# A change to a kernel

A Trainium2 kernel in Tile. Each change is traced through the code before it is run; then its result is given, and at the end why.

## The inputs

From the reference program:

~~~python
kernel_name = 'mk_adj_resnorm_d2_adj_512_70ba11'
def setup_inputs(seed: int = 0):
    np.random.seed(seed)
    _w = jnp.asarray
    def _rec_inputs():
        import jax
        import jax.numpy as jnp
        _gk = jax.random.key(seed)
        x = -0.0005207 + 1.001 * jax.random.normal(jax.random.fold_in(_gk, 1), (64, 256, 512), jnp.float32)
        _a = jax.random.bernoulli(jax.random.fold_in(_gk, 2), 0.0625, (64, 256, 256))
        _a = jnp.logical_or(_a, jnp.eye(256, dtype=bool))
        _af = _a.astype(jnp.float32)
        adj = _af
        _nm = jnp.ones((64, 256), dtype=bool)
        nodemask = _nm
        return x, adj, nodemask
    x, adj, nodemask = _rec_inputs()
    def _L0_gnn_setup():
        import jax, jax.numpy as jnp
        import numpy as np
        N = 4096
        F_IN = 512
        UNITS = 64
        HEADS = 8
        NEG_BIG = -10000000000.0
        key = jax.random.key(seed)
        ks = jax.random.split(key, 7)
        X = jax.random.normal(ks[0], (1, N, F_IN), dtype=jnp.float32)
        A = (jax.random.uniform(ks[1], (1, N, N)) < 0.008).astype(jnp.float32)
        A = jnp.maximum(A, jnp.eye(N, dtype=jnp.float32)[None])
        glorot = lambda k, shp: jax.random.uniform(k, shp, jnp.float32, -1.0, 1.0) * jnp.sqrt(6.0 / (shp[-2] + shp[-1]))
        W = glorot(ks[2], (HEADS, F_IN, UNITS))
        b = jnp.zeros((HEADS, UNITS), dtype=jnp.float32)
        a_self = glorot(ks[3], (HEADS, UNITS, 1))[..., 0]
        a_neigh = glorot(ks[4], (HEADS, UNITS, 1))[..., 0]
        return {'X': X, 'A': A, 'W': W, 'b': b, 'a_self': a_self, 'a_neigh': a_neigh}
    _L0_gnn_all = _L0_gnn_setup()
    _L0_gnn_in = {k: v for k, v in _L0_gnn_all.items() if k in ('W', 'b', 'a_self', 'a_neigh', )}
    del _L0_gnn_all
    def _L1_gnn_setup():
        import jax, jax.numpy as jnp
        import numpy as np
        HEADS = 8
        DIM_HEAD = 64
        LA = 0.33
        LD = 0.33
        LG = 0.33
        key = jax.random.key(seed)
        ks = jax.random.split(key, 6)
        B, N, D = (4, 1024, 512)
        inner = HEADS * DIM_HEAD
        x = jax.random.normal(ks[0], (B, N, D), jnp.float32)
        mask = jax.random.uniform(ks[1], (B, N)) < 0.9
        adjacency_mat = (jax.random.uniform(ks[2], (B, N, N)) < 0.05).astype(jnp.float32)
        distance_mat = jax.random.uniform(ks[3], (B, N, N), jnp.float32) * 5.0
        W_qkv = jax.random.normal(ks[4], (D, inner * 3), jnp.float32) * 0.02
        W_out = jax.random.normal(ks[5], (inner, D), jnp.float32) * 0.02
        b_out = jnp.zeros((D,), jnp.float32)
        return {'x': x, 'mask': mask, 'adjacency_mat': adjacency_mat, 'distance_mat': distance_mat, 'W_qkv': W_qkv, 'W_out': W_out, 'b_out': b_out}
    _L1_gnn_all = _L1_gnn_setup()
    _L1_gnn_in = {k: v for k, v in _L1_gnn_all.items() if k in ('W_qkv', 'W_out', 'b_out', )}
    del _L1_gnn_all
    return {
        "x": x,
        "adj": adj,
        "nodemask": nodemask,
        "L0_gnn_W": _L0_gnn_in["W"],
        "L0_gnn_b": _L0_gnn_in["b"],
        "L0_gnn_a_self": _L0_gnn_in["a_self"],
        "L0_gnn_a_neigh": _L0_gnn_in["a_neigh"],
        "L1_gnn_W_qkv": _L1_gnn_in["W_qkv"],
        "L1_gnn_W_out": _L1_gnn_in["W_out"],
        "L1_gnn_b_out": _L1_gnn_in["b_out"],
    }
~~~

## The kernel

This version passes the check below.

~~~python
from contextlib import ExitStack
import concourse.bass as bass
import concourse.tile as tile
from concourse import mybir
from concourse.masks import make_identity
from concourse._compat import with_exitstack
FT = mybir.dt.float32
U8 = mybir.dt.uint8
AF = mybir.ActivationFunctionType
ALU = mybir.AluOpType
AX = mybir.AxisListType
@with_exitstack
def kernel_body(
    ctx: ExitStack,
    tc: tile.TileContext,
    x: bass.AP,
    adj: bass.AP,
    nodemask: bass.AP,
    w0: bass.AP,
    b0: bass.AP,
    a_self: bass.AP,
    a_neigh: bass.AP,
    w_qkv: bass.AP,
    w_out: bass.AP,
    b_out: bass.AP,
    out: bass.AP,
):
    nc = tc.nc
    P = 128
    NB, N, F = x.shape
    H, _, U = w0.shape
    T = N // P
    C = F // P
    HG = H // 2
    UA = U + 1
    NEG = 1e10
    HIDE = 2.0**100
    TINY = 1e-30
    LA = 0.33
    L_BOTH = 0.33
    EPS = 1e-5
    consts = ctx.enter_context(tc.tile_pool(name="consts", bufs=1))
    io = ctx.enter_context(tc.tile_pool(name="io", bufs=3))
    work = ctx.enter_context(tc.tile_pool(name="work", bufs=2))
    small = ctx.enter_context(tc.tile_pool(name="small", bufs=4))
    dram = ctx.enter_context(
        tc.tile_pool(name="dram", bufs=3, space=bass.MemoryType.DRAM)
    )
    psum = ctx.enter_context(
        tc.tile_pool(name="psum", bufs=2, space=bass.MemoryType.PSUM)
    )
    def ps_tile(shape, name):
        return psum.tile(shape, FT, tag="mm", name=name, bufs=4)
    matmul = nc.tensor.matmul
    def transpose(dst, src):
        nc.tensor.transpose(dst, src, ident[: src.shape[0], : src.shape[0]])
    traced, last = set(), {}
    def in_order():
        new = []
        for ins in reversed(nc.cur_bb.bb.instructions):
            if ins.name in traced:
                break
            traced.add(ins.name)
            new.append(ins)
        for ins in reversed(new):
            if ins.engine in last:
                tc.add_manual_dep(
                    ins,
                    last[ins.engine],
                    mybir.DependencyInfo(
                        mybir.DependencyClass.NoSync, mybir.DependencyReason.DATA
                    ),
                    reason="order of the source",
                )
            last[ins.engine] = ins.name
    X, XB, ADJB, MROW = {}, {}, {}, {}
    B = 32
    Q = P // B
    def load_blocks(dst, src):
        for q in range(Q):
            nc.sync.dma_start(
                dst[q * B : (q + 1) * B],
                src.rearrange("(k r) (c q s) -> q r c k s", r=B, q=Q, s=B)[q],
            )
    def transpose_blocks(dst, src):
        nc.vector.transpose(
            dst.rearrange("p c n -> p (c n)"), src.rearrange("p c k s -> p (c k s)")
        )
    def load(b):
        if b > 0:
            XB[b] = io.tile([P, C, N // B, B], FT, tag="xb", name=f"xb_{b}", bufs=2)
            load_blocks(XB[b], x[b])
        ADJB[b] = io.tile([P, T, N // B, B], FT, tag="adj", name=f"adj_{b}", bufs=2)
        load_blocks(ADJB[b], adj[b])
        MROW[b] = io.tile([P, N], U8, tag="mask", name=f"mask_{b}", bufs=4)
        nc.sync.dma_start(MROW[b], nodemask[b].partition_broadcast(P))
    def load_rows(b):
        X[b] = io.tile([P, T, F], FT, tag="x", name=f"x_{b}", bufs=2)
        nc.sync.dma_start(X[b], x[b].rearrange("(t p) f -> p t f", p=P))
    load_rows(0)
    w0_sb = consts.tile([P, C, H, U], FT, name="w0_sb")
    a_bc = consts.tile([P, 2, F], FT, name="a_bc")
    mask_sb = io.tile([NB, N], U8, tag="mask", name="mask_sb", bufs=4)
    for c in range(C):
        nc.sync.dma_start(
            w0_sb[:, c], w0[:, c * P : (c + 1) * P, :].rearrange("h p u -> p h u")
        )
        if c == 0:
            nc.sync.dma_start(mask_sb, nodemask)
            for k, a in enumerate((a_self, a_neigh)):
                nc.sync.dma_start(
                    a_bc[:, k], a.rearrange("h u -> (h u)").partition_broadcast(P)
                )
    b0_bc = consts.tile([P, F], FT, name="b0_bc")
    nc.sync.dma_start(b0_bc, b0.rearrange("h u -> (h u)").partition_broadcast(P))
    load(0)
    if NB > 1:
        load(1)
    wqkv_sb = consts.tile([P, C, 3, H, U], FT, name="wqkv_sb")
    bo_bc = consts.tile([P, F], FT, name="bo_bc")
    wo_sb = consts.tile([P, C, F], FT, name="wo_sb")
    ident = consts.tile([P, P], FT, name="ident")
    make_identity(nc, ident)
    eps = consts.tile([P, 1], FT, name="eps")
    nc.vector.memset(eps, EPS)
    neg = consts.tile([P, 1], FT, name="neg")
    nc.vector.memset(neg, -NEG)
    ones = consts.tile([P, P // 4], FT, name="ones")
    nc.vector.memset(ones, 1.0 / LA)
    mhalf = consts.tile([P, T], FT, name="mhalf")
    nc.vector.memset(mhalf, -0.5)
    maskf = work.tile([NB, N], FT, tag="adjT", name="maskf", bufs=1)
    nc.vector.tensor_copy(maskf, mask_sb)
    pm = ps_tile([P, T, NB], "pm")
    for t in range(T):
        transpose(pm[:, t, :], maskf[:, t * P : (t + 1) * P])
    hide = consts.tile([P, T, NB], FT, name="hide")
    nc.vector.tensor_scalar(hide, pm, -1.0, HIDE, op0=ALU.add, op1=ALU.mult)
    m33 = consts.tile([P, T, NB], FT, name="m33")
    nc.vector.tensor_scalar_mul(m33, pm, L_BOTH)
    maskz = work.tile([NB, N], FT, tag="far", name="maskz", bufs=1)
    nc.vector.transpose(maskz, maskf)
    rowmask = consts.tile([P, NB // B, N // B, B], FT, name="rowmask")
    for g in range(NB // B):
        for k in range(Q):
            nc.sync.dma_start(
                rowmask[k * B : (k + 1) * B, g].rearrange("p i b -> p (i b)"),
                maskz[g * B : (g + 1) * B, :],
            )
    def load_weights1():
        for s in range(3):
            for c in range(C):
                nc.sync.dma_start(
                    wqkv_sb[:, c, s],
                    w_qkv[c * P : (c + 1) * P, :].rearrange(
                        "p (h s u) -> p s h u", s=3, u=U
                    )[:, s],
                )
        nc.sync.dma_start(bo_bc, b_out.partition_broadcast(P))
        nc.sync.dma_start(wo_sb, w_out.rearrange("(c p) f -> p c f", p=P))
        for c in range(C):
            nc.vector.tensor_scalar_mul(wqkv_sb[:, c, 0], wqkv_sb[:, c, 0], U**-0.5)
    def weighted(g, t, weights, v, b, what):
        av = ps_tile([P, HG, UA], f"av_{what}_{b}_{g}_{t}")
        for k in range(HG):
            h = g * HG + k
            for j in range(T):
                matmul(
                    av[:, k, :],
                    weights[h][:, j, t * P : (t + 1) * P],
                    v[:, j, h, :],
                    start=(j == 0),
                    stop=(j == T - 1),
                )
        return av
    def layernorm(dst, src, b, what):
        mv = small.tile([P, T, 2], FT, tag="mv", name=f"mv_{what}_{b}")
        for t in range(T):
            st = small.tile([P, 6], FT, tag="st", name=f"st_{what}_{b}_{t}")
            nc.vector.bn_stats(st, src[:, t, :])
            nc.vector.bn_aggr(mv[:, t, :], st)
        rstd = small.tile([P, T], FT, tag="rstd", name=f"rstd_{what}_{b}")
        nc.gpsimd.tensor_scalar_add(rstd, mv[:, :, 1], EPS)
        nc.gpsimd.tensor_tensor(rstd, rstd, mhalf, op=ALU.pow)
        def apply():
            shift = small.tile([P, T], FT, tag="shift", name=f"shift_{what}_{b}")
            nc.vector.scalar_tensor_tensor(
                shift, mv[:, :, 0], -1.0, rstd, op0=ALU.mult, op1=ALU.mult
            )
            for t in range(T):
                nc.scalar.activation(
                    dst[:, t, :],
                    src[:, t, :],
                    AF.Identity,
                    bias=shift[:, t : t + 1],
                    scale=rstd[:, t : t + 1],
                )
        return apply
    V0, GB, CCOL, AT, CT = {}, {}, {}, {}, {}
    def proj0(b):
        xT = work.tile([P, C, N], FT, tag="xT", name=f"xT_{b}")
        feat = work.tile([P, T, H, U], FT, tag="feat", name=f"feat_{b}", bufs=1)
        V0[b] = work.tile([P, T, H, UA], FT, tag="v0", name=f"v0_{b}", bufs=1)
        GB[b] = work.tile([P, H, N + 1], FT, tag="gb", name=f"gb_{b}", bufs=1)
        ecol = small.tile([P, T, 2, H], FT, tag="ecol", name=f"ecol_{b}", bufs=2)
        CCOL[b] = small.tile([P, T, H], FT, tag="ccol", name=f"ccol_{b}", bufs=2)
        wcol = small.tile([P, T, H], FT, tag="wcol", name=f"wcol_{b}", bufs=2)
        pa = work.tile([P, T, N], FT, tag="adjT", name=f"adjT_{b}", bufs=1)
        def adjacency():
            AT[b] = work.tile([P, T, N], FT, tag="at", name=f"at_{b}", bufs=1)
            CT[b] = work.tile([P, T, N], FT, tag="ct", name=f"ct_{b}", bufs=3)
            far = work.tile([P, T, N], FT, tag="far", name=f"far_{b}", bufs=1)
            nc.scalar.activation(far, pa, AF.Exp, scale=-1.0)
            nc.scalar.activation(AT[b], pa, AF.Exp, bias=neg, scale=NEG)
            nc.vector.tensor_add(CT[b], pa, far)
            mrow = small.tile([P, N], FT, tag="mf", name=f"mf_{b}", bufs=1)
            nc.gpsimd.tensor_copy(mrow, MROW[b])
            for j in range(T):
                nc.vector.scalar_tensor_tensor(
                    CT[b][:, j, :],
                    CT[b][:, j, :],
                    m33[:, j, b : b + 1],
                    mrow,
                    op0=ALU.mult,
                    op1=ALU.mult,
                )
            even = work.tile([P, N], FT, tag="far", name=f"even_{b}", bufs=1)
            nc.gpsimd.tensor_scalar(
                even, mrow, -LA / N, LA / N, op0=ALU.mult, op1=ALU.add
            )
            for j in range(T):
                nc.gpsimd.tensor_add(CT[b][:, j, :], CT[b][:, j, :], even)
        def from_rows():
            for t in range(T):
                pt = ps_tile([P, C, P], f"pt_{b}_{t}")
                for c in range(C):
                    transpose(pt[:, c, :], X[b][:, t, c * P : (c + 1) * P])
                nc.scalar.copy(xT[:, :, t * P : (t + 1) * P], pt)
        def rows():
            pr = ps_tile([H, 2, N], f"pr_{b}")
            for s in range(2):
                for t in range(T):
                    transpose(pr[:, s, t * P : (t + 1) * P], ecol[:, t, s, :])
            grow = small.tile([H, N + 1], FT, tag="grow", name=f"grow_{b}", bufs=1)
            nb = small.tile([H, 1], FT, tag="nb", name=f"nb_{b}", bufs=2)
            nc.vector.tensor_reduce(grow[:, N : N + 1], pr[:, 1, :], AX.X, ALU.max)
            nc.vector.tensor_scalar_mul(nb, grow[:, N : N + 1], -0.8)
            nc.scalar.activation(
                grow[:, :N], pr[:, 0, :], AF.Exp, bias=nb, scale=-0.8
            )
            nc.vector.tensor_scalar(
                grow[:, :N], grow[:, :N], 1.0, TINY, op0=ALU.min, op1=ALU.max
            )
            gs = dram.tile([H, N + 1], FT, tag="gs", name=f"gs_{b}")
            nc.sync.dma_start(gs, grow)
            nc.sync.dma_start(
                GB[b].rearrange("p h n -> p (h n)"),
                gs.rearrange("h n -> (h n)").partition_broadcast(P),
            )
        def columns():
            nd = small.tile([P, T, H], FT, tag="nd", name=f"nd_{b}", bufs=2)
            nc.vector.tensor_sub(
                nd,
                ecol[:, :, 1, :],
                GB[b][:, :, N].unsqueeze(1).to_broadcast([P, T, H]),
            )
            nc.scalar.activation(CCOL[b], nd, AF.Exp, scale=0.8)
            nc.scalar.activation(wcol, nd, AF.Exp, scale=0.2)
        def features(t):
            pf = ps_tile([P, F], f"pf_{b}_{t}")
            for c in range(C):
                matmul(
                    pf,
                    xT[:, c, t * P : (t + 1) * P],
                    w0_sb[:, c].rearrange("p h u -> p (h u)"),
                    start=(c == 0),
                    stop=(c == C - 1),
                )
            nc.vector.tensor_add(feat[:, t].rearrange("p h u -> p (h u)"), pf, b0_bc)
            prod = work.tile([P, 2, F], FT, tag="prod", name=f"prod_{b}_{t}", bufs=1)
            nc.vector.tensor_mul(prod, pf.unsqueeze(1).to_broadcast([P, 2, F]), a_bc)
            nc.vector.tensor_reduce(
                ecol[:, t],
                prod.rearrange("p s (h u) -> p s h u", u=U),
                AX.X,
                ALU.add,
            )
        def scaled(t):
            nc.gpsimd.tensor_mul(
                V0[b][:, t, :, :U],
                feat[:, t],
                wcol[:, t, :].unsqueeze(2).to_broadcast([P, H, U]),
            )
            nc.gpsimd.tensor_copy(V0[b][:, t, :, U], wcol[:, t, :])
        return dict(
            xT=lambda: transpose_blocks(xT, XB[b]),
            xT_rows=from_rows,
            aT=lambda: transpose_blocks(pa, ADJB[b]),
            rows=rows,
            columns=columns,
            adjacency=adjacency,
            features=features,
            scaled=scaled,
        )
    X1, NORM = {}, {}
    def attend0(b):
        o = work.tile([P, T, F], FT, tag="o", name=f"o0_{b}", bufs=1)
        pT = {}
        def weights(h):
            pT[h] = work.tile([P, T, N], FT, tag="pT", name=f"pT_{b}_{h}", bufs=8)
            for j in range(T):
                nc.vector.scalar_tensor_tensor(
                    pT[h][:, j, :],
                    GB[b][:, h, :N],
                    CCOL[b][:, j, h : h + 1],
                    AT[b][:, j, :],
                    op0=ALU.max,
                    op1=ALU.mult,
                )
        def values(g, t):
            av = weighted(g, t, pT, V0[b], b, "h0")
            rec = small.tile([P, HG], FT, tag="rec", name=f"rec0_{b}_{g}_{t}")
            nc.vector.reciprocal(rec, av[:, :, U])
            s = slice(g * HG * U, (g + 1) * HG * U)
            nc.vector.tensor_mul(
                o[:, t, s].rearrange("p (h u) -> p h u", u=U),
                av[:, :, :U],
                rec.unsqueeze(2).to_broadcast([P, HG, U]),
            )
        def end():
            X1[b] = io.tile([P, T, F], FT, tag="x1", name=f"x1_{b}", bufs=3)
            for t in range(T):
                nc.vector.scalar_tensor_tensor(
                    o[:, t, :], o[:, t, :], 0.0, X[b][:, t, :], op0=ALU.max, op1=ALU.add
                )
            NORM["l0", b] = layernorm(X1[b], o, b, "l0")
            X.pop(b)
        return dict(
            weights=weights, values=values, end=end, norm=lambda: NORM.pop(("l0", b))()
        )
    QK, V1 = {}, {}
    def proj1(b):
        hT = work.tile([P, C, N], FT, tag="xT", name=f"hT_{b}")
        QK[b] = work.tile([P, HG, 2, N], FT, tag="qk", name=f"qk_{b}", bufs=1)
        V1[b] = work.tile([P, T, H, U], FT, tag="v1", name=f"v1_{b}")
        hb = io.tile([P, C, N // B, B], FT, tag="hb", name=f"hb_{b}", bufs=1)
        hs = dram.tile([N, F], FT, tag="hs", name=f"hs_{b}")
        def rows_to_blocks():
            nc.sync.dma_start(hs.rearrange("(t p) f -> p t f", p=P), X1[b])
            load_blocks(hb, hs)
        def qk(g):
            pq = ps_tile([P, 2, N], f"pq_{b}_{g}")
            for s in range(2):
                for c in range(C):
                    matmul(
                        pq[:, s, :],
                        wqkv_sb[:, c, s, 2 * g : 2 * g + 2, :].rearrange(
                            "p h u -> p (h u)"
                        ),
                        hT[:, c, :],
                        start=(c == 0),
                        stop=(c == C - 1),
                    )
            nc.scalar.copy(QK[b][:, g], pq)
        def values(t):
            pv = ps_tile([P, F], f"pv_{b}_{t}")
            for c in range(C):
                matmul(
                    pv,
                    hT[:, c, t * P : (t + 1) * P],
                    wqkv_sb[:, c, 2].rearrange("p h u -> p (h u)"),
                    start=(c == 0),
                    stop=(c == C - 1),
                )
            nc.scalar.copy(V1[b][:, t].rearrange("p h u -> p (h u)"), pv)
        return dict(
            blocks=rows_to_blocks,
            hT=lambda: transpose_blocks(hT, hb),
            qk=qk,
            values=values,
        )
    PROBS, REC = {}, {}
    def softmax1(b):
        PROBS[b] = [
            work.tile([P, 2, T, N], FT, tag="p", name=f"p_{b}_{g}", bufs=4)
            for g in range(HG)
        ]
        both = {}
        def scores(g):
            pz = psum.tile([P, 2, T, N], FT, tag="sc", name=f"pz_{b}_{g}", bufs=2)
            for j in range(T):
                for r in range(2):
                    rows = slice(r * U, (r + 1) * U)
                    matmul(
                        pz[:, r, j, :],
                        QK[b][rows, g, 1, j * P : (j + 1) * P],
                        QK[b][rows, g, 0, :],
                        start=True,
                        stop=True,
                    )
            p = PROBS[b][g]
            for j in range(T):
                nc.scalar.activation(
                    p[:, :, j, :], pz[:, :, j, :], AF.Exp, bias=hide[:, j, b : b + 1]
                )
            both[g] = work.tile([P, 2, N], FT, tag="both", name=f"both_{b}_{g}", bufs=4)
            nc.vector.scalar_tensor_tensor(
                both[g], p[:, :, 0, :], TINY, p[:, :, 1, :], op0=ALU.add, op1=ALU.add
            )
        def sums(pd, g):
            for r in range(2):
                k = 2 * (g % 2) + r
                matmul(
                    pd[k * 32 : (k + 1) * 32, g // 2, :],
                    ones,
                    both[g][:, r, :],
                    start=True,
                    stop=True,
                    tile_position=(0, 32 * k),
                )
        PD = {}
        def row_sums():
            pd = ps_tile([P, 2, N], f"pd_{b}")
            for g in range(HG):
                sums(pd, g)
            PD[0] = pd
        def invert():
            K = 2 * N // B
            zd = work.tile([P, K, B], FT, tag="far", name=f"zd_{b}", bufs=1)
            nc.vector.transpose(
                zd.rearrange("p k s -> p (k s)"), PD[0].rearrange("p g n -> p (g n)")
            )
            inv = small.tile([P, K], FT, tag="inv", name=f"inv_{b}", bufs=2)
            nc.vector.reciprocal(inv, zd[:, :, 0])
            nc.vector.tensor_mul(
                inv.rearrange("p (g i) -> p g i", g=2),
                inv.rearrange("p (g i) -> p g i", g=2),
                rowmask[:, b // B, :, b % B].unsqueeze(1).to_broadcast([P, 2, N // B]),
            )
            nc.vector.tensor_copy(zd, inv.unsqueeze(2).to_broadcast([P, K, B]))
            rec = work.tile([P, 2, N], FT, tag="rec1", name=f"rec1_{b}", bufs=1)
            nc.vector.transpose(
                rec.rearrange("p g n -> p (g n)"), zd.rearrange("p k s -> p (k s)")
            )
            REC[b] = work.tile([P, 4, 2, N], FT, tag="rb", name=f"rb_{b}", bufs=1)
            rs = dram.tile([4, 2, N], FT, tag="rs", name=f"rs_{b}")
            nc.sync.dma_start(rs, rec[0:P:32])
            nc.sync.dma_start(
                REC[b].rearrange("p k g n -> p (k g n)"),
                rs.rearrange("k g n -> (k g n)").partition_broadcast(P),
            )
        return dict(scores=scores, sums=row_sums, invert=invert)
    def attend1(b):
        oT = work.tile([P, C, N], FT, tag="oT", name=f"oT_{b}", bufs=1)
        av = {}
        def weights(g):
            p, k = PROBS[b][g], 2 * (g % 2)
            nc.vector.tensor_mul(
                p,
                p,
                REC[b][:, k : k + 2, g // 2, :]
                .unsqueeze(2)
                .to_broadcast([P, 2, T, N]),
            )
            nc.vector.tensor_add(
                p, p, CT[b].unsqueeze(1).to_broadcast([P, 2, T, N])
            )
        def values(g):
            if g % 2 == 0:
                av[0] = ps_tile([P, 2, N], f"av1_{b}_{g}")
            for j in range(T):
                for r in range(2):
                    matmul(
                        av[0][r * U : (r + 1) * U, g % 2, :],
                        V1[b][:, j, 2 * g + r, :],
                        PROBS[b][g][:, r, j, :],
                        start=(j == 0),
                        stop=(j == T - 1),
                    )
            if g % 2 == 1:
                nc.scalar.copy(oT[:, g - 1 : g + 1, :], av[0])
        def residual():
            for t in range(T):
                nc.gpsimd.tensor_add(X1[b][:, t, :], X1[b][:, t, :], bo_bc)
        def project(t):
            po = ps_tile([P, F], f"po_{b}_{t}")
            for c in range(C):
                matmul(
                    po,
                    oT[:, c, t * P : (t + 1) * P],
                    wo_sb[:, c, :],
                    start=(c == 0),
                    stop=(c == C - 1),
                )
            nc.vector.tensor_add(X1[b][:, t, :], po, X1[b][:, t, :])
        def end():
            NORM["l1", b] = layernorm(X1[b], X1[b], b, "l1")
        def store():
            NORM.pop(("l1", b))()
            nc.sync.dma_start(out[b].rearrange("(t p) f -> p t f", p=P), X1[b])
        return dict(
            weights=weights, residual=residual, values=values, project=project, end=end, store=store
        )
    stages = dict(
        proj0=proj0, attend0=attend0, proj1=proj1, softmax1=softmax1, attend1=attend1
    )
    S = {}
    def do(stage, b, step, *args):
        if 0 <= b < NB:
            if (stage, b) not in S:
                S[stage, b] = stages[stage](b)
            S[stage, b][step](*args)
            in_order()
    def start():
        do("proj0", 0, "xT_rows")
        do("proj0", 0, "features", 0)
        do("proj0", 0, "features", 1)
        do("proj0", 0, "rows")
        do("proj0", 0, "aT")
        do("proj0", 0, "adjacency")
        do("proj0", 0, "columns")
        for t in range(T):
            do("proj0", 0, "scaled", t)
    def attention0_beside_projections1(b):
        do("proj1", b - 1, "qk", 0)
        if b + 2 < NB:
            load(b + 2)
        if b + 1 < NB:
            load_rows(b + 1)
        do("attend1", b - 3, "end")
        if b > 0:
            do("proj0", b, "columns")
            for t in range(T):
                do("proj0", b, "scaled", t)
        do("proj1", b - 1, "qk", 1)
        for h in range(H):
            do("attend0", b, "weights", h)
            if h == 0:
                do("attend1", b - 3, "store")
        do("proj1", b - 1, "qk", 2)
        do("attend1", b - 2, "weights", 0)
        do("attend0", b, "values", 0, 0)
        do("proj1", b - 1, "qk", 3)
        do("attend0", b, "values", 0, 1)
        do("attend1", b - 2, "weights", 1)
        do("proj1", b - 1, "values", 0)
        do("attend0", b, "values", 1, 0)
        do("proj0", b + 1, "xT")
        do("attend1", b - 2, "weights", 2)
        do("proj0", b + 1, "features", 0)
        do("attend1", b - 2, "weights", 3)
        do("attend0", b, "values", 1, 1)
        do("attend0", b, "end")
        do("proj0", b + 1, "aT")
        do("attend0", b, "norm")
        do("proj1", b, "blocks")
        do("attend1", b - 2, "residual")
        do("proj1", b - 1, "values", 1)
    def attention1_beside_projections0(b):
        for g in range(HG):
            do("attend1", b - 2, "values", g)
        do("proj0", b + 1, "adjacency")
        do("softmax1", b - 1, "scores", 0)
        do("softmax1", b - 1, "scores", 1)
        do("proj0", b + 1, "features", 1)
        do("softmax1", b - 1, "scores", 2)
        do("softmax1", b - 1, "scores", 3)
        do("attend1", b - 2, "project", 0)
        do("proj0", b + 1, "rows")
        do("proj1", b, "hT")
        do("attend1", b - 2, "project", 1)
        do("softmax1", b - 1, "sums")
        do("softmax1", b - 1, "invert")
    def end():
        b = NB - 1
        do("proj1", b, "qk", 0)
        do("attend1", b - 2, "end")
        do("attend1", b - 2, "store")
        do("proj1", b, "qk", 1)
        for g in range(HG):
            do("attend1", b - 1, "weights", g)
        do("proj1", b, "qk", 2)
        do("proj1", b, "qk", 3)
        for g in range(HG):
            do("attend1", b - 1, "values", g)
        do("softmax1", b, "scores", 0)
        do("softmax1", b, "scores", 1)
        do("proj1", b, "values", 0)
        do("softmax1", b, "scores", 2)
        do("softmax1", b, "scores", 3)
        do("attend1", b - 1, "residual")
        do("attend1", b, "residual")
        do("proj1", b, "values", 1)
        do("softmax1", b, "sums")
        do("softmax1", b, "invert")
        do("attend1", b - 1, "project", 0)
        do("attend1", b - 1, "project", 1)
        do("attend1", b - 1, "end")
        do("attend1", b - 1, "store")
        for g in range(HG):
            do("attend1", b, "weights", g)
            do("attend1", b, "values", g)
        do("attend1", b, "project", 0)
        do("attend1", b, "project", 1)
        do("attend1", b, "end")
        do("attend1", b, "store")
    in_order()
    start()
    load_weights1()
    in_order()
    for b in range(NB):
        attention0_beside_projections1(b)
        attention1_beside_projections0(b)
    end()
_INS = [
    "x",
    "adj",
    "nodemask",
    "L0_gnn_W",
    "L0_gnn_b",
    "L0_gnn_a_self",
    "L0_gnn_a_neigh",
    "L1_gnn_W_qkv",
    "L1_gnn_W_out",
    "L1_gnn_b_out",
]
def kernel(**inputs):
    import numpy as _np
    import concourse.bacc as _bacc
    import concourse.tile as _tile
    from concourse import mybir as _mybir
    from concourse.bass_utils import run_bass_kernel_spmd as _run
    nc = _bacc.Bacc("TRN2", target_bir_lowering=False, num_devices=1)
    arrays, args = {}, []
    for name in _INS:
        a = _np.ascontiguousarray(inputs[name])
        if a.dtype == _np.bool_:
            a = a.view(_np.uint8)
        arrays[f"in_{name}_dram"] = a
        args.append(
            nc.dram_tensor(
                f"in_{name}_dram",
                a.shape,
                _mybir.dt.from_np(a.dtype),
                kind="ExternalInput",
            ).ap()
        )
    args.append(
        nc.dram_tensor(
            "out_0_dram", inputs["x"].shape, _mybir.dt.float32, kind="ExternalOutput"
        ).ap()
    )
    with _tile.TileContext(nc) as tc:
        kernel_body(tc, *args)
    r = _run(nc, [arrays], core_ids=[0])
    return r.results[0]["out_0_dram"]
~~~

## The check

Each version is built for the chip and then run in the instruction-level simulator with its race detector on. The run must end, and the outputs must be finite and agree with the reference within bounds. A version can fail by a data race, a semaphore race, a deadlock, NaN or inf, wrong values, a read of memory that it has not written, or a refusal by the build. The simulator fills memory that was never written with NaN and refuses most reads of bytes that still belong to an earlier tile. Tile gives a tile its slot at its first write; tiles of one tag take their slots in the order in which the code first writes them, while other ready work may be reordered; a deadlock over slots is found when the kernel is built.

## Change 1, to the kernel above

~~~diff
--- before.py
+++ after.py
@@ -33,6 +33,7 @@
     C = F // P
     HG = H // 2
     UA = U + 1
+    UX = U + 2
     NEG = 1e10
     HIDE = 2.0**100
     TINY = 1e-30
@@ -98,24 +99,27 @@
         X[b] = io.tile([P, T, F], FT, tag="x", name=f"x_{b}", bufs=2)
         nc.sync.dma_start(X[b], x[b].rearrange("(t p) f -> p t f", p=P))
     load_rows(0)
-    w0_sb = consts.tile([P, C, H, U], FT, name="w0_sb")
-    a_bc = consts.tile([P, 2, F], FT, name="a_bc")
+    w0_sb = consts.tile([P, C, H, UX], FT, name="w0_sb")
+    a_bc = io.tile([P, 2, H, U], FT, tag="x1", name="a_bc", bufs=3)
     mask_sb = io.tile([NB, N], U8, tag="mask", name="mask_sb", bufs=4)
     for c in range(C):
         nc.sync.dma_start(
-            w0_sb[:, c], w0[:, c * P : (c + 1) * P, :].rearrange("h p u -> p h u")
+            w0_sb[:, c, :, :U],
+            w0[:, c * P : (c + 1) * P, :].rearrange("h p u -> p h u"),
         )
         if c == 0:
             nc.sync.dma_start(mask_sb, nodemask)
             for k, a in enumerate((a_self, a_neigh)):
                 nc.sync.dma_start(
-                    a_bc[:, k], a.rearrange("h u -> (h u)").partition_broadcast(P)
-                )
-    b0_bc = consts.tile([P, F], FT, name="b0_bc")
-    nc.sync.dma_start(b0_bc, b0.rearrange("h u -> (h u)").partition_broadcast(P))
+                    a_bc[:, k].rearrange("p h u -> p (h u)"),
+                    a.rearrange("h u -> (h u)").partition_broadcast(P),
+                )
+    b0_bc = consts.tile([P, H, UX], FT, name="b0_bc")
+    nc.vector.memset(b0_bc, 0.0)
+    nc.sync.dma_start(
+        b0_bc[:, :, :U], b0.rearrange("h u -> (h u)").partition_broadcast(P)
+    )
     load(0)
-    if NB > 1:
-        load(1)
     wqkv_sb = consts.tile([P, C, 3, H, U], FT, name="wqkv_sb")
     bo_bc = consts.tile([P, F], FT, name="bo_bc")
     wo_sb = consts.tile([P, C, F], FT, name="wo_sb")
@@ -129,6 +133,14 @@
     nc.vector.memset(ones, 1.0 / LA)
     mhalf = consts.tile([P, T], FT, name="mhalf")
     nc.vector.memset(mhalf, -0.5)
+    for c in range(C):
+        prod = work.tile([P, 2, H, U], FT, tag="p", name=f"wa_{c}", bufs=4)
+        nc.vector.tensor_mul(
+            prod, w0_sb[:, c, :, :U].unsqueeze(1).to_broadcast([P, 2, H, U]), a_bc
+        )
+        nc.vector.tensor_reduce(
+            w0_sb[:, c, :, U:].rearrange("p h s -> p s h"), prod, AX.X, ALU.add
+        )
     maskf = work.tile([NB, N], FT, tag="adjT", name="maskf", bufs=1)
     nc.vector.tensor_copy(maskf, mask_sb)
     pm = ps_tile([P, T, NB], "pm")
@@ -168,12 +180,12 @@
                 matmul(
                     av[:, k, :],
                     weights[h][:, j, t * P : (t + 1) * P],
-                    v[:, j, h, :],
+                    v[:, j, h, :UA],
                     start=(j == 0),
                     stop=(j == T - 1),
                 )
         return av
-    def layernorm(dst, src, b, what):
+    def layernorm(src, b, what):
         mv = small.tile([P, T, 2], FT, tag="mv", name=f"mv_{what}_{b}")
         for t in range(T):
             st = small.tile([P, 6], FT, tag="st", name=f"st_{what}_{b}_{t}")
@@ -189,7 +201,7 @@
             )
             for t in range(T):
                 nc.scalar.activation(
-                    dst[:, t, :],
+                    src[:, t, :],
                     src[:, t, :],
                     AF.Identity,
                     bias=shift[:, t : t + 1],
@@ -199,12 +211,9 @@
     V0, GB, CCOL, AT, CT = {}, {}, {}, {}, {}
     def proj0(b):
         xT = work.tile([P, C, N], FT, tag="xT", name=f"xT_{b}")
-        feat = work.tile([P, T, H, U], FT, tag="feat", name=f"feat_{b}", bufs=1)
-        V0[b] = work.tile([P, T, H, UA], FT, tag="v0", name=f"v0_{b}", bufs=1)
+        V0[b] = work.tile([P, T, H, UX], FT, tag="v0", name=f"v0_{b}", bufs=1)
         GB[b] = work.tile([P, H, N + 1], FT, tag="gb", name=f"gb_{b}", bufs=1)
-        ecol = small.tile([P, T, 2, H], FT, tag="ecol", name=f"ecol_{b}", bufs=2)
         CCOL[b] = small.tile([P, T, H], FT, tag="ccol", name=f"ccol_{b}", bufs=2)
-        wcol = small.tile([P, T, H], FT, tag="wcol", name=f"wcol_{b}", bufs=2)
         pa = work.tile([P, T, N], FT, tag="adjT", name=f"adjT_{b}", bufs=1)
         def adjacency():
             AT[b] = work.tile([P, T, N], FT, tag="at", name=f"at_{b}", bufs=1)
@@ -240,7 +249,7 @@
             pr = ps_tile([H, 2, N], f"pr_{b}")
             for s in range(2):
                 for t in range(T):
-                    transpose(pr[:, s, t * P : (t + 1) * P], ecol[:, t, s, :])
+                    transpose(pr[:, s, t * P : (t + 1) * P], V0[b][:, t, :, U + s])
             grow = small.tile([H, N + 1], FT, tag="grow", name=f"grow_{b}", bufs=1)
             nb = small.tile([H, 1], FT, tag="nb", name=f"nb_{b}", bufs=2)
             nc.vector.tensor_reduce(grow[:, N : N + 1], pr[:, 1, :], AX.X, ALU.max)
@@ -261,37 +270,30 @@
             nd = small.tile([P, T, H], FT, tag="nd", name=f"nd_{b}", bufs=2)
             nc.vector.tensor_sub(
                 nd,
-                ecol[:, :, 1, :],
+                V0[b][:, :, :, U + 1],
                 GB[b][:, :, N].unsqueeze(1).to_broadcast([P, T, H]),
             )
             nc.scalar.activation(CCOL[b], nd, AF.Exp, scale=0.8)
-            nc.scalar.activation(wcol, nd, AF.Exp, scale=0.2)
+            nc.scalar.activation(V0[b][:, :, :, U], nd, AF.Exp, scale=0.2)
         def features(t):
-            pf = ps_tile([P, F], f"pf_{b}_{t}")
-            for c in range(C):
-                matmul(
-                    pf,
-                    xT[:, c, t * P : (t + 1) * P],
-                    w0_sb[:, c].rearrange("p h u -> p (h u)"),
-                    start=(c == 0),
-                    stop=(c == C - 1),
-                )
-            nc.vector.tensor_add(feat[:, t].rearrange("p h u -> p (h u)"), pf, b0_bc)
-            prod = work.tile([P, 2, F], FT, tag="prod", name=f"prod_{b}_{t}", bufs=1)
-            nc.vector.tensor_mul(prod, pf.unsqueeze(1).to_broadcast([P, 2, F]), a_bc)
-            nc.vector.tensor_reduce(
-                ecol[:, t],
-                prod.rearrange("p s (h u) -> p s h u", u=U),
-                AX.X,
-                ALU.add,
-            )
+            for g in range(2):
+                s = slice(g * HG, (g + 1) * HG)
+                pf = ps_tile([P, HG, UX], f"pf_{b}_{t}_{g}")
+                for c in range(C):
+                    matmul(
+                        pf,
+                        xT[:, c, t * P : (t + 1) * P],
+                        w0_sb[:, c, s],
+                        start=(c == 0),
+                        stop=(c == C - 1),
+                    )
+                nc.vector.tensor_add(V0[b][:, t, s], pf, b0_bc[:, s])
         def scaled(t):
             nc.gpsimd.tensor_mul(
                 V0[b][:, t, :, :U],
-                feat[:, t],
-                wcol[:, t, :].unsqueeze(2).to_broadcast([P, H, U]),
-            )
-            nc.gpsimd.tensor_copy(V0[b][:, t, :, U], wcol[:, t, :])
+                V0[b][:, t, :, :U],
+                V0[b][:, t, :, U : U + 1].to_broadcast([P, H, U]),
+            )
         return dict(
             xT=lambda: transpose_blocks(xT, XB[b]),
             xT_rows=from_rows,
@@ -304,7 +306,6 @@
         )
     X1, NORM = {}, {}
     def attend0(b):
-        o = work.tile([P, T, F], FT, tag="o", name=f"o0_{b}", bufs=1)
         pT = {}
         def weights(h):
             pT[h] = work.tile([P, T, N], FT, tag="pT", name=f"pT_{b}_{h}", bufs=8)
@@ -318,22 +319,28 @@
                     op1=ALU.mult,
                 )
         def values(g, t):
+            if b not in X1:
+                X1[b] = io.tile([P, T, F], FT, tag="x1", name=f"x1_{b}", bufs=3)
             av = weighted(g, t, pT, V0[b], b, "h0")
             rec = small.tile([P, HG], FT, tag="rec", name=f"rec0_{b}_{g}_{t}")
             nc.vector.reciprocal(rec, av[:, :, U])
             s = slice(g * HG * U, (g + 1) * HG * U)
             nc.vector.tensor_mul(
-                o[:, t, s].rearrange("p (h u) -> p h u", u=U),
+                X1[b][:, t, s].rearrange("p (h u) -> p h u", u=U),
                 av[:, :, :U],
                 rec.unsqueeze(2).to_broadcast([P, HG, U]),
             )
         def end():
-            X1[b] = io.tile([P, T, F], FT, tag="x1", name=f"x1_{b}", bufs=3)
             for t in range(T):
                 nc.vector.scalar_tensor_tensor(
-                    o[:, t, :], o[:, t, :], 0.0, X[b][:, t, :], op0=ALU.max, op1=ALU.add
-                )
-            NORM["l0", b] = layernorm(X1[b], o, b, "l0")
+                    X1[b][:, t, :],
+                    X1[b][:, t, :],
+                    0.0,
+                    X[b][:, t, :],
+                    op0=ALU.max,
+                    op1=ALU.add,
+                )
+            NORM["l0", b] = layernorm(X1[b], b, "l0")
             X.pop(b)
         return dict(
             weights=weights, values=values, end=end, norm=lambda: NORM.pop(("l0", b))()
@@ -479,6 +486,31 @@
                     )
             if g % 2 == 1:
                 nc.scalar.copy(oT[:, g - 1 : g + 1, :], av[0])
+        PO = {}
+        def values_project(g):
+            pav = ps_tile([P, N], f"av1_{b}_{g}")
+            for j in range(T):
+                for r in range(2):
+                    matmul(
+                        pav[r * U : (r + 1) * U, :],
+                        V1[b][:, j, 2 * g + r, :],
+                        PROBS[b][g][:, r, j, :],
+                        start=(j == 0),
+                        stop=(j == T - 1),
+                    )
+            nc.scalar.copy(oT[:, g, :], pav)
+            if g == 0:
+                PO[0] = psum.tile([P, T, F], FT, tag="sc", name=f"po_{b}", bufs=2)
+            for t in range(T):
+                matmul(
+                    PO[0][:, t, :],
+                    oT[:, g, t * P : (t + 1) * P],
+                    wo_sb[:, g, :],
+                    start=(g == 0),
+                    stop=(g == C - 1),
+                )
+                if g == C - 1:
+                    nc.vector.tensor_add(X1[b][:, t, :], PO[0][:, t, :], X1[b][:, t, :])
         def residual():
             for t in range(T):
                 nc.gpsimd.tensor_add(X1[b][:, t, :], X1[b][:, t, :], bo_bc)
@@ -494,12 +526,18 @@
                 )
             nc.vector.tensor_add(X1[b][:, t, :], po, X1[b][:, t, :])
         def end():
-            NORM["l1", b] = layernorm(X1[b], X1[b], b, "l1")
+            NORM["l1", b] = layernorm(X1[b], b, "l1")
         def store():
             NORM.pop(("l1", b))()
             nc.sync.dma_start(out[b].rearrange("(t p) f -> p t f", p=P), X1[b])
         return dict(
-            weights=weights, residual=residual, values=values, project=project, end=end, store=store
+            weights=weights,
+            residual=residual,
+            values=values,
+            values_project=values_project,
+            project=project,
+            end=end,
+            store=store,
         )
     stages = dict(
         proj0=proj0, attend0=attend0, proj1=proj1, softmax1=softmax1, attend1=attend1
@@ -513,8 +551,8 @@
             in_order()
     def start():
         do("proj0", 0, "xT_rows")
-        do("proj0", 0, "features", 0)
-        do("proj0", 0, "features", 1)
+        for t in range(T):
+            do("proj0", 0, "features", t)
         do("proj0", 0, "rows")
         do("proj0", 0, "aT")
         do("proj0", 0, "adjacency")
@@ -540,20 +578,20 @@
         do("proj1", b - 1, "qk", 2)
         do("attend1", b - 2, "weights", 0)
         do("attend0", b, "values", 0, 0)
+        do("proj0", b + 1, "xT")
         do("proj1", b - 1, "qk", 3)
+        do("attend1", b - 2, "weights", 1)
         do("attend0", b, "values", 0, 1)
-        do("attend1", b - 2, "weights", 1)
         do("proj1", b - 1, "values", 0)
+        do("attend1", b - 2, "weights", 2)
+        do("attend1", b - 2, "weights", 3)
         do("attend0", b, "values", 1, 0)
-        do("proj0", b + 1, "xT")
-        do("attend1", b - 2, "weights", 2)
-        do("proj0", b + 1, "features", 0)
-        do("attend1", b - 2, "weights", 3)
         do("attend0", b, "values", 1, 1)
         do("attend0", b, "end")
-        do("proj0", b + 1, "aT")
+        do("proj0", b + 1, "features", 0)
         do("attend0", b, "norm")
         do("proj1", b, "blocks")
+        do("proj0", b + 1, "aT")
         do("attend1", b - 2, "residual")
         do("proj1", b - 1, "values", 1)
     def attention1_beside_projections0(b):
@@ -567,10 +605,10 @@
         do("softmax1", b - 1, "scores", 3)
         do("attend1", b - 2, "project", 0)
         do("proj0", b + 1, "rows")
+        do("softmax1", b - 1, "sums")
+        do("softmax1", b - 1, "invert")
         do("proj1", b, "hT")
         do("attend1", b - 2, "project", 1)
-        do("softmax1", b - 1, "sums")
-        do("softmax1", b - 1, "invert")
     def end():
         b = NB - 1
         do("proj1", b, "qk", 0)
@@ -581,31 +619,33 @@
             do("attend1", b - 1, "weights", g)
         do("proj1", b, "qk", 2)
         do("proj1", b, "qk", 3)
-        for g in range(HG):
-            do("attend1", b - 1, "values", g)
+        do("attend1", b - 1, "values", 0)
+        do("attend1", b - 1, "values", 1)
+        do("attend1", b - 1, "residual")
+        do("attend1", b, "residual")
         do("softmax1", b, "scores", 0)
         do("softmax1", b, "scores", 1)
         do("proj1", b, "values", 0)
+        do("attend1", b - 1, "values", 2)
+        do("attend1", b - 1, "values", 3)
         do("softmax1", b, "scores", 2)
         do("softmax1", b, "scores", 3)
-        do("attend1", b - 1, "residual")
-        do("attend1", b, "residual")
-        do("proj1", b, "values", 1)
+        do("attend1", b - 1, "project", 0)
         do("softmax1", b, "sums")
         do("softmax1", b, "invert")
-        do("attend1", b - 1, "project", 0)
+        do("proj1", b, "values", 1)
         do("attend1", b - 1, "project", 1)
         do("attend1", b - 1, "end")
         do("attend1", b - 1, "store")
         for g in range(HG):
             do("attend1", b, "weights", g)
-            do("attend1", b, "values", g)
-        do("attend1", b, "project", 0)
-        do("attend1", b, "project", 1)
+            do("attend1", b, "values_project", g)
         do("attend1", b, "end")
         do("attend1", b, "store")
     in_order()
     start()
+    if NB > 1:
+        load(1)
     load_weights1()
     in_order()
     for b in range(NB):
~~~

### Trace

1. The hunks, in order.
 - `UX = U + 2`: 66.
 - `w0_sb` widens to [128,4,8,66]; `a_bc` moves into pool `io`, tag `x1`; `b0_bc` becomes [128,8,66], zeroed and then filled by a DMA; `load(1)` leaves the preamble.
 - A new loop over c writes columns 64 and 65 of `w0_sb` through `prod`, tag `p`.
 - `weighted` reads `v[:, j, h, :UA]`; `layernorm` works in place.
 - `feat`, `ecol`, `wcol`, per-batch `prod` and `o` go; `V0` is [128,2,8,66]; `rows`, `columns`, `features` and `scaled` use its columns 64 and 65.
 - `X1[b]` is created in `attend0.values`.
 - `values_project` is added: bank tag `mm` for `pav`, tag `sc` for `PO`.
 - The two loop halves and `end` are reordered; `load(1)` follows `start()`.

2. Weights. The c-th DMA writes `w0_sb[:, c, :, :U]` as [128,8,64] from a [128,8,64] source. The loop multiplies it by `a_bc`, both [128,2,8,64], and the reduction yields [128,2,8], which matches `w0_sb[:, c, :, U:].rearrange("p h s -> p s h")`. c=0..3 fills all 264 extra elements per partition, before `start()`. Column 64 is w·a_self and column 65 is w·a_neigh. Are the scores the same as before? The old `prod` used `pf` before the bias, and `b0_bc` is zero in columns 64 and 65 by the memset, so x·(w·a) is the same number apart from rounding. The memset and the DMA overlap in bytes, and Tile orders that pair.

3. The bias DMA: `b0_bc[:, :, :U]` is [128,8,64], while the source `b0.rearrange("h u -> (h u)").partition_broadcast(P)` is [128,512]. Is that legal? Both sides carry 512 elements per partition in the same order, so the bytes land correctly if element counts decide. Elsewhere the code flattens the destination to match, as in `a_bc[:, k].rearrange("p h u -> p (h u)")`; here the 66 pitch forbids it. The Trainium skill does not say whether shapes must agree. No printed line shows a refusal, so this stays a residual risk.

4. Slots of `x1`, three of 4096 bytes. `a_bc` is 2*8*64*4 = 4096 bytes and is written first; its last reader is the loop at c=3. x1_0 and x1_1 take the other two, and x1_2 takes the one freed by `a_bc`. Does the earlier first write in `values(0, 0)` wait for something later? x1_3 needs x1_0, whose last access is the output DMA in `store` for b-3=0. That is issued at `if h == 0:`, ahead of `values(0, 0)` of b=3. At b=63, x1_60 is stored at the same point. The wait points backward.

5. `V0` has one slot. v0_{b+1} is first written by `features(b+1, 0)`, now after `do("attend0", b, "values", 1, 1)`, the last reader of v0_b. At b=0, `start` writes v0_0, and features(1,0) follows values(1,1) of batch 0. The old position, before values(1,1), would have locked up; the new one does not.

6. Column reuse in `V0`. Every feature add writes [128,4,66] for g=0 and 1, so all columns are filled for both t. `rows` transposes columns 64 and 65; `columns` reads 65 for `nd`; then Exp writes 64 from `nd`. The Exp overwrites the self score after `rows` has read it, a write after read through one tile that Tile tracks. `scaled` multiplies columns 0..63 in place by column 64 broadcast; its output does not cover column 64. All operands are SBUF, legal for GpSimd. `weighted` takes 65 columns, the last being wcol as before.

7. PSUM. `pf` is 264 fp32 = 1056 bytes, one bank. `mm` holds four banks, and `sc` two tiles of 4096 bytes, so eight in all. `PO[0][:, t, :]` is 2048 bytes, one bank per t. Two groups are open across g=0..3, but in different banks; the Trainium skill's page on PSUM says a `first_mm` matmul clears bits over its own bank and the written quadrants only. `pav` opens its r=0 and r=1 groups together on rows 0-63 and 64-127, which are different quadrants. At g=3 the vector add reads t=0's bank while the tensor engine writes t=1's bank: no collision, and each add follows its own stop matmul by a tile dependency.

8. `xT` has two slots: xT_{b+1} now precedes qk 3 and `values` of b-1. Live at that point are hT_{b-1} and xT_{b+1}; xT_b ended with features(b,1) in the previous trip. hT_b then needs hT_{b-1}, last read by `do("proj1", b - 1, "values", 1)`, before `hT`. Closed.

9. Loads. `load(1)` after `start()`: adj_1 and xb_1 take free slots. `load(2)` in trip 0 needs xb_2 (second slot) and adj_2 (adj_0, read by aT(0) in `start`). In a middle trip adj_{b+2} needs adj_b, read by aT(b) in trip b-1. Moving `aT` behind `blocks` keeps it inside the same trip, before `adjacency`. `maskf` frees tag `adjT` after its transposes, before aT(0).

10. `end()`, b=63. Tag `p` has four slots: p_63_0 and p_63_1 need p_62_0 and p_62_1, read by values(62,0) and values(62,1) printed just before. p_63_2 and p_63_3 follow values(62,2) and (62,3). `sums`/`invert` of 63 follow all four weights of 62, so `rb` is free. `oT` of 63 follows project(62,1). `PO` of 63 follows the last `pz`. V1[63] of t=1 is written before `values_project`, and `residual` of 63 comes before its adds. In the main loop `sums`/`invert` ahead of `hT` touch only `both`, `far`, `rec1` and `rb`; `far` was done in `adjacency`.

11. In-place normalisation: `end` writes max(X1,0)+X into X1 elementwise, bn_stats reads it, and the Identity activation overwrites the same elements one for one. `blocks` then sends X1 after the norm; the later bias add on GpSimd waits for that DMA by the tile dependency. Space falls: feat, o, prod and a_bc give back 16 KiB, against under 1 KiB added.

12. Weighing. No slot cycle, unwritten byte, shared bank or altered value has appeared. The riskiest new access is the write of v0_{b+1}, closed by `features` standing after values(1,1); the unresolved remainder is the shape form of the `b0_bc` DMA, which could only be a build refusal. The forecast is a pass.

Verdict before the run: it passes the check (chance of passing: 73 in 100).

### Result

The version passed the check.

## Why change 1 passed

A near version deadlocked:

~~~text
DeadlockException: Deadlock detected!
Tile p_63_0_22377 (needed by I-22386, InstActivation from kernel.py::410) is waiting for a slot of tag 'p' of pool 'work' (bufs=4); all of that tag's slots are held by p_62_0_22239, p_62_1_22240, p_62_2_22241, p_62_3_22242.
Tile pz_63_2_22405 (needed by I-22406, InstMatmult from kernel.py::401) is waiting for a slot of tag 'sc' of pool 'psum' (bufs=2); all of that tag's slots are held by pz_63_0_22381, pz_63_1_22390.
If the tiles on a line above must be live at the same time, raise bufs= for their tag or give some of them another tag.
  line 691, in kernel: with _tile.TileContext(nc) as tc:
~~~

From that version to this one:

~~~diff
--- before.py
+++ after.py
@@ -620,17 +620,19 @@
         do("proj1", b, "qk", 2)
         do("proj1", b, "qk", 3)
+        do("attend1", b - 1, "values", 0)
+        do("attend1", b - 1, "values", 1)
+        do("attend1", b - 1, "residual")
+        do("attend1", b, "residual")
         do("softmax1", b, "scores", 0)
         do("softmax1", b, "scores", 1)
         do("proj1", b, "values", 0)
+        do("attend1", b - 1, "values", 2)
+        do("attend1", b - 1, "values", 3)
         do("softmax1", b, "scores", 2)
         do("softmax1", b, "scores", 3)
-        for g in range(HG):
-            do("attend1", b - 1, "values", g)
+        do("attend1", b - 1, "project", 0)
         do("softmax1", b, "sums")
         do("softmax1", b, "invert")
-        do("attend1", b - 1, "residual")
-        do("attend1", b, "residual")
         do("proj1", b, "values", 1)
-        do("attend1", b - 1, "project", 0)
         do("attend1", b - 1, "project", 1)
         do("attend1", b - 1, "end")
~~~

The tightest place is `end()` at b=63. Tag `p` has four slots, all held by p_62_0 to p_62_3 after the weights of 62, and each is freed only by the matmuls of `do("attend1", b - 1, "values", g)`. `in_order()` fixes each engine's order to that of the source.

In the near version those four calls stood after all four `scores`. The message names both waits: p_63_0 needs a slot held by the p_62 tiles, and pz_63_2 needs one of the two `sc` slots held by pz_63_0 and pz_63_1. pz_63_0 is released only after the Exp that writes p_63_0, which waits for the matmuls of values 0 of 62. Those come behind the matmuls of pz_63_2 on the tensor engine, and these wait for pz_63_0: a cycle.

Here values 0 and 1 precede scores 0 and 1, and values 2 and 3 precede scores 2 and 3, so each p_63_g finds p_62_g released by earlier work. The rule comes from the message and the code (`bufs=4`, `bufs=2`, `in_order()`). The original kernel issued all four values before any score. The build found the deadlock, so that version gave no program.

On a chip. No chip run of this version is shown, and a pass in the simulator leaves that open.

The trace in hindsight. Step 10 decided it: "p_63_0 and p_63_1 need p_62_0 and p_62_1, read by values(62,0) and values(62,1) printed just before".

False: step 2, "fills all 264 extra elements per partition"; C*H*2 = 4*8*2 = 64 (264 is the `pf` count). Step 10, "touch only `both`, `far`, `rec1` and `rb`"; `sums` and `invert` also use `pd` of tag `mm`, `inv`, `rs` and `rowmask`.

Step 5's "would have locked up" is a guess, not run: two `pf` tiles leave `mm` slots for the last values matmuls.

The pass settles step 3's doubt about a refusal: the build took the [128,8,64] against [128,512] DMA. It does not show where the bytes land, because `L0_gnn_b` is `jnp.zeros` in the inputs and any placement of zeros over `b0_bc` gives the same values.

To carry over. When a change reorders stages whose engine order is fixed by the source, check for each tag that the last readers of the old tiles stand before the first writes of the new ones, and follow a wait through the other tags, such as PSUM, that the same stage holds.
